# A change to a kernel

A Trainium2 kernel in raw Bass. Each change is traced through the code before it is run; then its result is given, and at the end why.

## The inputs

From the reference program:

~~~python
kernel_name = 'mk_gnn_resnorm_d2_gnn_r8_74b7f2'
~~~

The reference program's inputs, by name, type and shape:

~~~text
x: float32 [12500, 128]
src: int32 [400000]
dst: int32 [400000]
edge_attr_64: float32 [400000, 64]
L0_gnn_W1: float32 [128, 192]
L0_gnn_b1: float32 [128]
L0_gnn_W2: float32 [128, 128]
L0_gnn_b2: float32 [128]
L0_gnn_Wih: float32 [384, 128]
L0_gnn_bih: float32 [384]
L0_gnn_Whh: float32 [384, 128]
L0_gnn_bhh: float32 [384]
L1_gnn_weight: float32 [128, 128]
L1_gnn_root_weight: float32 [128, 128]
L1_gnn_bias: float32 [128]
~~~

## The kernel

This version passes the check below. Parts that the changes do not touch are left out, as marked.

~~~python
from contextlib import ExitStack
import concourse.bass as bass
from concourse import mybir
fp32 = mybir.dt.float32
fp16 = mybir.dt.float16
fp8 = mybir.dt.float8e3
int32 = mybir.dt.int32
ALU = mybir.AluOpType
ACT = mybir.ActivationFunctionType
AX = mybir.AxisListType
NODES, EDGES, D, DE = 12500, 400000, 128, 64
P = 128
TILES = EDGES // P
BT = 5
BLOCKS = TILES // BT
BE = BT * P
SEGW = 32
GN = 4
# ... lines 19 to 24 left out
W = NP // P
GR = P // GN
# ... lines 27 to 37 left out
WB = 7
# ... lines 39 to 52 left out
C, LOS = 49, 256
LH = LOS // 2
RW = 2 * C
NG = NP // 2
GB = 10
PAIRS = GB // 2
PH = 32
PT = 5
PN = PT * P
OPEN = 36
ITER = 18
TAIL = BLOCKS - OPEN - ITER * PH
ACC = 1792
# ... lines 66 to 69 left out
RING = 7
AR = 3
AG = 10 * PH * GB
BANK = (0, 1, 2, 0, 1)
# ... lines 74 to 76 left out
class Place:
# ... lines 78 to 80 left out
    def sb(self, name, shape, dt=fp32):
        return self.ctx.enter_context(self.nc.sbuf_tensor(self.prefix + name, shape, dt))
    def ps(self, name, cols=512):
        return self.ctx.enter_context(self.nc.psum_tensor(self.prefix + name, [P, cols], fp32))
    def sem(self, name):
        sem = self.ctx.enter_context(self.nc.semaphore(self.prefix + name))
        Place.taken.append(sem.num)
        return sem
    def sems(self, name, n):
        return [self.sem(f"{name}{k}") for k in range(n)]
class Shared:
    pass
def reach(eng, sem, value):
    if not isinstance(value, int) or value > 0:
        eng.wait_ge(sem, value)
class Step:
    def __init__(self, i, c, un=UN):
        self.i, self.c, self.un = i, c, un
    def times(self, n, plus=0):
        return self.i * (n * self.un) + (n * self.c + plus)
    def turn(self, ring, n, back=0):
        return self.i * (n * (self.un // ring)) + n * (self.c // ring + 1 - back)
    def back(self, n):
        return Step(self.i, self.c - n, self.un)
# ... lines 105 to 114 left out
def prologue(nc, h):
    NT = WB
    TC = NT * P
# ... lines 118 to 127 left out
    with ExitStack() as ctx:
        m = Place(nc, ctx, "prologue")
        xt = [m.sb(f"xt{k}", [D, TC]) for k in range(2)]
# ... lines 131 to 134 left out
        c1, lo = dst4[:].bitcast(fp32), src4[:].bitcast(fp32)
# ... lines 136 to 145 left out
        before, less, prev = m.sb("before", [C, LOS]), m.sb("less", [C, LOS]), m.sb("prev", [C, 1])
        first = m.sb("first", [C, P])
# ... lines 148 to 152 left out
        deg2 = h.deg_own
        rows, both = m.sb("rows", [P, 1]), m.sb("both", [P, 1])
# ... lines 155 to 168 left out
        xt_in, src_in, dst_in = m.sems("xt_in", 2), m.sem("src_in"), m.sem("dst_in")
# ... lines 170 to 174 left out
        split, onehots, counted = m.sem("split"), m.sem("onehots"), m.sem("counted")
# ... lines 176 to 237 left out
        def _(act):
# ... lines 239 to 249 left out
            def e_copy(n):
# ... lines 251 to 254 left out
                tiles = pair_tiles(n)
# ... lines 256 to 338 left out
        def _(dve):
# ... lines 340 to 408 left out
            def keys(q):
                n = len(quad_tiles(q)) * P
                cols = slice(q * 4 * P, q * 4 * P + n)
# ... lines 412 to 475 left out
        def _(pe):
# ... lines 477 to 492 left out
            def count(q):
                pe.wait_ge(onehots, q + 1)
                for t in range(SQ):
                    last = nc.tensor.matmul(psh[0:W, 0:P], oh_hi[q % 2][:, t, :], oh_lo[q % 2][:, t, :],
                                            start=(q == 0 and t == 0), stop=(q == 3 and t == SQ - 1))
                last.then_inc(counted, 1)
# ... lines 499 to 560 left out
class Phase:
    def __init__(self, i, p, tiles=PT, col=0):
        self.i, self.p, self.tiles, self.col = i, p, tiles, col
    def n(self, per, plus=0):
        return self.i * per + (self.p * per + plus)
YR = 5
# ... lines 567 to 575 stand in the diff
    return list(range(first, first + table.get(k, 0)))
def strips_of(k, p):
# ... lines 578 to 584 stand in the diff
def block_loop(eng, body):
    for c in range(OPEN):
        body(Step(0, c))
    for c in range(OPEN, BLOCKS):
        p, k = divmod(c - OPEN, PH)
        body(Step(0, c), k, Phase(0, p))
def stream(nc, h):
    with ExitStack() as ctx:
        m = Place(nc, ctx, "stream")
        acc = m.sb("acc", [P, ACC])
# ... lines 595 to 601 left out
        col1 = [m.sb(f"col1{k}", [P, GB, LOS], fp16) for k in range(2)]
        a_sb = [m.sb(f"a_sb{k}", [P, PAIRS, 2 * LOS], fp8) for k in range(AR)]
        xt, xq = m.sb("xt", [D, PN]), m.sb("xq", [P, PT, D])
        deg2 = m.sb("deg2", [2, PN])
        rz, nn = m.sb("rz", [P, PT, 2 * D]), m.sb("nn", [P, PT, D])
        df, vb = m.sb("df", [P, PT, D]), m.sb("vb", [P, PT, D])
        st, mv = m.sb("st", [P, PT, 6]), m.sb("mv", [P, PT, 2])
        var, std, rstd = m.sb("var", [P, PT]), m.sb("std", [P, PT]), m.sb("rstd", [P, PT])
        tt = xb = m.sb("xb", [P, PT, D])
# ... lines 611 to 617 stand in the diff
        oo = [yg[x][:, 0:4, :] for x in (2, 3)]
        pair = [hid[x][:, 0:4, :] for x in range(2)]
        fst, fmv = m.sb("fst", [P, 4, 6]), [m.sb(f"fmv{k}", [P, 4, 2]) for k in range(2)]
        fstd, frstd, fmid = [[m.sb(f"{x}{k}", [P, 4]) for k in range(2)] for x in ("fstd", "frstd", "fmid")]
        tiny = m.sb("tiny", [P, 1])
        pse2 = m.ps("pse", 1024)
        pse = [pse2[:, 512 * k:512 * (k + 1)] for k in range(2)]
        psa4 = m.ps("psa", 2048)
        psa = [psa4[:, 512 * k:512 * (k + 1)] for k in range(3)]
        psw = [m.ps(f"psw{k}") for k in range(2)]
# ... lines 628 to 638 stand in the diff
        seg1_ready, agg_done = m.sem("seg1_ready"), m.sem("agg_done")
        twin_ready, hot_ready, a_done, a_out = m.sem("twin_ready"), m.sem("hot_ready"), m.sem("a_done"), m.sem("a_out")
        ea_ready, cleared, rolled = m.sem("ea_ready"), m.sem("cleared"), m.sem("rolled")
        xt_in, deg_in, ones_set = m.sem("xt_in"), m.sem("deg_in"), m.sem("ones_set")
        xq_turned, xq_ready, g_done, rz_ready = m.sem("xq_turned"), m.sem("xq_ready"), m.sem("g_done"), m.sem("rz_ready")
        rh_done, t_ready, n_ready, mix = m.sem("rh_done"), m.sem("t_ready"), m.sem("n_ready"), m.sem("mix")
# ... lines 645 to 651 stand in the diff
        deg_summed, deg_total, told = m.sem("deg_summed"), m.sem("deg_total"), m.sem("told")
        fstats, fstd_ready, frstd_ready = m.sem("fstats"), m.sem("fstd_ready"), m.sem("frstd_ready")
        out_ready, out_stored = m.sem("out_ready"), m.sems("out_stored", 2)
        block = ctx.enter_context(nc.Block())
        LAST = [Phase(0, ITER), Phase(0, ITER + 1, 3, PN)]
        QP = (C + 1) // 2
        def strips_in(q):
            return range(2 * q, min(2 * q + 2, C))
        def sub(q):
            return 2 * len(strips_in(q))
        @block.sync
        def _(sp):
            def load_idx(s, n):
                k = s.c // (PH // 2) % 2
                if s.c >= PH:
                    for x in range(YR):
                        b = s.back(PH // 2 + 1 + x)
                        sp.wait_ge(gathered[b.c % YR], b.turn(YR, 16 * BT))
                sp.dma_start(idx[k][:, 0:n, :], h.src_idx[bass.ds(s.times(1), n)].rearrange("b p t -> p b t")).then_inc(idx_in[k], 16)
            def load_phase(ph):
                n = ph.tiles * P
                sp.wait_ge(g_done, ph.n(PT, 1))
                sp.dma_start(xt[:, 0:n], h.xT[:, bass.ds(ph.n(PN), n)]).then_inc(xt_in, 16)
                sp.dma_start(deg2[0:1, 0:n], h.deg[:, bass.ds(ph.n(PN), n)]).then_inc(deg_in, 16)
            def load_strip(ph, c, to, arrived):
                n, at = ph.tiles * (P // 2), ph.n(PN // 2)
                for e in range(2):
                    sp.dma_start(to[e::2, 0:ph.tiles, :].bitcast(fp16),
                                 h.A[at // AG][e * C + c:e * C + c + 1, at % AG * LH:(at % AG + n) * LH].rearrange("a (t g l) -> (a g) t l", g=64, l=LH)
                                 ).then_inc(arrived, 16)
            def store_r(ph):
                n = ph.tiles * P
# ... lines 684 to 700 stand in the diff
                        if c >= RING:
                            sp.wait_ge(strip_done, ph.n(C, c - RING + 1))
# ... lines 703 to 736 stand in the diff
                if s.c < AHEAD:
                    return
                if s.c % (PH // 2) == 0:
                    pool.wait_ge(idx_in[s.c // (PH // 2) % 2], s.turn(PH, 16))
# ... lines 741 to 748 left out
            def load_r(q):
                if q >= 3:
                    pool.wait_ge(o_ready, 4 * (q - 2))
                for p in (ITER, ITER + 1):
                    if q == p * PN // (2 * LOS):
                        pool.wait_ge(r_stored, 16 * (p + 1) + 1)
                pool.dma_start(rr[q % 3][:, 0:sub(q), :], h.r[2 * q * LOS:(2 * q * LOS + sub(q) * P), :].rearrange("(e p) f -> p e f", p=P)).then_inc(r_in[q % 3], 16)
            pool.wait_ge(relu_done, BLOCKS)
            pool.wait_ge(r_stored, 16 * ITER + 1)
# ... lines 758 to 760 left out
        def _(act):
            def store_a(s):
                act.wait_ge(a_out, s.times(PAIRS, PAIRS))
                at = s.c * GB
                act.dma_start(h.A[at // AG][:, at % AG * LH:(at % AG + GB) * LH],
                              a_sb[s.c % AR][0:RW].rearrange("p g l -> p (g l)").bitcast(fp16)).then_inc(a_stored[s.c % AR], 16)
# ... lines 767 to 794 stand in the diff
                act.wait_ge(t_ready, ph.n(PT, T))
                nc.scalar.activation(nn[:, 0:T], tt[:, 0:T], ACT.Tanh).then_inc(n_ready, 1)
            def root_of_variance(ph):
                T = ph.tiles
                act.wait_ge(var_ready, ph.n(1, 1))
                nc.scalar.activation(std[:, 0:T], var[:, 0:T], ACT.Sqrt).then_inc(std_ready, 1)
            def high_half(ph):
                T = ph.tiles
                act.wait_ge(xb_ready, ph.n(1, 1))
                if not ph.col:
# ... lines 805 to 835 stand in the diff
            keep_x(LAST[1])
            act.wait_ge(ones_set, 6)
            def keep_degrees(q):
                act.wait_ge(prod_done, strips_in(q)[-1] + 1)
                n = len(strips_in(q))
                nc.scalar.copy(degs[:, 4 * q:4 * q + 2 * n].rearrange("p (c e) -> p c e", e=2),
# ... lines 842 to 872 left out
        def _(dve):
            V = nc.vector
            regs = [dve.alloc_register(f"place{k}") for k in range(8)]
            seg_at = []
# ... lines 877 to 879 left out
            def add_segment(s, at):
                dve.wait_ge(e_done, s.times(2, 4 if s.c < BLOCKS - 1 else 3))
                reach(dve, agg_done, s.times(1))
                V.tensor_tensor(acc[:, bass.ds(at, SEGW)], acc[:, bass.ds(at, SEGW)], pse[1][:, 2 * D:2 * D + SEGW],
                                ALU.add).then_inc(agg_done, 1)
            def add_gathered(s, half):
                lo, hi = ((0, 3), (3, BT))[half]
                dve.wait_ge(e_done, s.times(2, half + 1))
                if half == 0:
                    dve.wait_ge(gathered[s.c % YR], s.turn(YR, 16 * BT))
                V.tensor_tensor(yg[s.c % YR][:, lo:hi, :], pse[half][:, 0:(hi - lo) * D].rearrange("p (t d) -> p t d", d=D),
                                yg[s.c % YR][:, lo:hi, :], ALU.add).then_inc(sum_done, 1)
            def twins(s):
                w = twin[s.c % 2]
                V.tensor_copy(w[:], h.keys[:, :, bass.ds(s.times(GB), GB)].unsqueeze(3).broadcast_to([P, 2, GB, 2])
                              ).then_inc(twin_ready, 1)
# ... lines 896 to 899 left out
            def rows(s):
                dve.wait_ge(twin_ready, s.times(1, 1))
                reach(dve, a_done, s.times(PAIRS, -PAIRS))
                V.tensor_tensor(row1[s.c % 2][:].rearrange("p g (a b) -> p g a b", b=2), paired(RW, GB),
                                twin_of(s, 0, 0, GB, RW), ALU.is_equal)
            def cols(s, half):
                lo, hi = ((0, 6), (6, GB))[half]
                V.tensor_tensor(col1[s.c % 2][:, lo:hi, :].rearrange("p g (a b) -> p g a b", b=2), paired(LOS, hi - lo),
                                twin_of(s, 1, lo, hi, LOS), ALU.is_equal).then_inc(hot_ready, 1)
# ... lines 909 to 916 left out
            def candidate(ph, t):
# ... lines 918 to 921 left out
                V.tensor_tensor(tt[:, t, :], tt[:, t, :], w[:, 0:D], ALU.add).then_inc(t_ready, 1)
            def blend(ph):
                T = ph.tiles
                dve.wait_ge(n_ready, ph.n(1, 1))
                V.tensor_tensor(df[:, 0:T], xq[:, 0:T], nn[:, 0:T], ALU.subtract).then_inc(mix, 1)
                dve.wait_ge(mix, ph.n(3, 1))
                V.tensor_tensor(df[:, 0:T], df[:, 0:T], rz[:, 0:T, D:], ALU.mult).then_inc(mix, 1)
                V.tensor_tensor(nn[:, 0:T], nn[:, 0:T], xq[:, 0:T], ALU.add).then_inc(mix, 1)
                dve.wait_ge(mix, ph.n(3, 3))
                V.tensor_tensor(vb[:, 0:T], df[:, 0:T], nn[:, 0:T], ALU.add).then_inc(v_done, 1)
# ... lines 932 to 934 left out
                dve.wait_ge(stats, ph.n(2 * PT, T))
                for t in range(T):
                    V.bn_aggr(mv[:, t, :], st[:, t, :]).then_inc(stats, 1)
                dve.wait_ge(stats, ph.n(2 * PT, 2 * T))
                V.tensor_scalar(var[:, 0:T], mv[:, 0:T, 1], EPS, None, ALU.add).then_inc(var_ready, 1)
            def centre(ph):
                T = ph.tiles
                dve.wait_ge(std_ready, ph.n(1, 1))
                V.reciprocal(rstd[:, 0:T], std[:, 0:T]).then_inc(rstd_ready, 1)
                dve.wait_ge(rstd_ready, ph.n(1, 1))
                dve.wait_ge(xtb_ready, ph.n(1, 1))
                for t in range(T):
                    last = V.tensor_scalar(xb[:, t, :], vb[:, t, :], mv[:, t, 0:1], rstd[:, t:t + 1],
                                           ALU.subtract, ALU.mult)
                last.then_inc(xb_ready, 1)
            def gate_work(k, ph):
# ... lines 951 to 962 stand in the diff
                V.scalar_tensor_tensor(zz[:, 0:T, 1, 0:D - 1], xb[:, 0:T, 0:D - 1], SCALE, zz[:, 0:T, 0, 0:D - 1], ALU.mult,
                                       ALU.subtract).then_inc(z_ready, 1)
            def root_sum(ph):
                T = ph.tiles
                dve.wait_ge(r_done, ph.n(1, 1))
                dve.wait_ge(r_stored, ph.n(16, 1))
                for lo in range(0, T, 4):
                    hi = min(lo + 4, T)
                    last = V.tensor_tensor(rb[:, lo:hi, :], root_bank(ph)[lo // 4][:, 0:(hi - lo) * D].rearrange("p (t d) -> p t d", d=D),
                                           tall(h.bias_b[:], hi - lo), ALU.add)
                last.then_inc(r_ready, 1)
            def roll(ph):
                dve.wait_ge(g_done, ph.n(PT, PT + 1))
                dve.wait_ge(agg_done, ph.n(PH, OPEN + PH - 1))
                V.tensor_copy(acc[:, 0:PN], acc[:, PN:2 * PN]).then_inc(rolled, 1)
                dve.wait_ge(rolled, ph.n(3, 1))
                V.tensor_copy(acc[:, PN:ACC - PN], acc[:, 2 * PN:ACC]).then_inc(rolled, 1)
                dve.wait_ge(rolled, ph.n(3, 2))
                V.memset(acc[:, ACC - PN:], 0.0).then_inc(rolled, 1)
                dve.wait_ge(rolled, ph.n(3, 3))
            def body(s, k=None, ph=None):
# ... lines 984 to 991 left out
                units = units_of(k, ph.p) if k is not None else []
                done = {n: u // 2 for n, u in enumerate(units) if u % 2}
                def add_at(*slots):
                    for n in slots:
                        if n in done:
                            add_strip(ph, done[n])
                if k == 0:
                    dve.wait_ge(cleared, 5)
# ... lines 1000 to 1032 stand in the diff
                    roll(ph)
            V.memset(acc[:], 0.0).then_inc(cleared, 1)
            for k in range(2):
# ... lines 1036 to 1039 left out
            V.memset(deg2[:], 1.0).then_inc(ones_set, 1)
# ... lines 1041 to 1044 left out
            V.tensor_copy(ramp_bank[:, 0:LOS // 2], h.iota_lo[:, 0:LOS].bitcast(fp32)).then_inc(ramp_set, 1)
            dve.wait_ge(ramp_set, 1)
            twins(Step(0, 0))
            rows(Step(0, 0))
            for x in range(2):
                cols(Step(0, 0), x)
# ... lines 1051 to 1071 stand in the diff
                                last_bank[c % 4][:, 0:LOS], ALU.add).then_inc(strip_added, 1)
            def count(q):
                dve.wait_ge(degs_kept, q + 1)
                V.tensor_scalar(inv[q % 2][:, 0:sub(q)], degs[:, 4 * q:4 * q + sub(q)], 1.0, SCALE, ALU.max, ALU.mult).then_inc(inv_max, 1)
# ... lines 1076 to 1078 left out
            def output(q):
# ... lines 1080 to 1082 left out
                for x in range(sub(q)):
                    V.scalar_tensor_tensor(oo[q % 2][:, x, :], made[:, 2 * (q % 2) + x // 2, x % 2 * (D + 1):x % 2 * (D + 1) + D],
                                           inv[q % 2][:, x:x + 1], rr[q % 3][:, x, :], ALU.mult, ALU.add).then_inc(o_ready, 1)
# ... lines 1086 to 1125 left out
        def _(pe):
# ... lines 1127 to 1135 left out
            def edge_product(s, half):
                lo, hi = ((0, 3), (3, BT))[half]
# ... lines 1138 to 1142 left out
            def counts(s, j):
                if j in (0, 3):
                    pe.wait_ge(hot_ready, s.times(2, 1 if j == 0 else 2))
                reach(pe, a_out, s.times(PAIRS, SPENT[j]))
                for e in range(2):
                    last = nc.tensor.matmul(psa[BANK[j]][0:RW, e * LOS:(e + 1) * LOS], row1[s.c % 2][:, 2 * j + e, :],
                                            col1[s.c % 2][:, 2 * j + e, :], start=True, stop=True)
                last.then_inc(a_done, 1)
            def accumulate(bank, zz, tiles, lo, hi, first=True, final=True):
                for n in range(lo, hi):
                    last = nc.tensor.matmul(bank[:, 0:LOS], zz[:, n // 2, n % 2, :], tiles[:, n // 2, :],
                                            start=(first and n == 0), stop=(final and n == hi - 1))
                return last
            def unit(ph, u):
                c, e = u // 2, u % 2
# ... lines 1158 to 1164 stand in the diff
                        pe.wait_ge(strip_added, ph.n(C, c - 1))
# ... lines 1166 to 1204 stand in the diff
                for t in range(ph.tiles):
# ... lines 1206 to 1250 stand in the diff
                nc.tensor.matmul(gate_bank(LAST[1], t)[:, 0:3 * D], acc[:, PN + t * P:PN + (t + 1) * P], h.wc[:], start=False,
                                 stop=True).then_inc(g_done, 1)
            def first_part(bank, c, final):
# ... lines 1254 to 1277 stand in the diff
                    pe.wait_ge(r_ready, ITER + 1)
                reach(pe, o_ready, 4 * (c // 2 - 1))
                for e in range(2):
                    last = nc.tensor.matmul(made[:, c % 4, e * (D + 1):(e + 1) * (D + 1)], sums[:, c * LOS + e * P:c * LOS + (e + 1) * P],
                                            h.wext[:], start=True, stop=True)
                last.then_inc(prod_done, 1)
            for c in range(C + 1):
# ... lines 1285 to 1290 stand in the diff
            pe.wait_ge(deg_summed, 1)
            nc.tensor.matmul(pse[0][0:1, 0:1], degsum[:], h.ones[:, 0:1], start=True, stop=True).then_inc(deg_total, 1)
def general(nc, h, layer):
    with ExitStack() as ctx:
# ... lines 1295 to 1304 left out
        pse = m.ps("pse", 1024)
# ... lines 1306 to 1419 left out
def recover(nc, h):
    BC = WB * P
    with ExitStack() as ctx:
        m = Place(nc, ctx, "recover")
        xt = [m.sb(f"gxt{k}", [D, BC]) for k in range(2)]
        xq = [m.sb(f"gxq{k}", [P, WB, D]) for k in range(2)]
        deg2 = [m.sb(f"deg2{k}", [2, BC]) for k in range(2)]
        ag = [m.sb(f"ag{k}", [D, WB, P]) for k in range(2)]
        rz = [m.sb(f"rz{k}", [P, WB, 2 * D]) for k in range(2)]
# ... lines 1429 to 1435 left out
        xt_in, xq_in, deg_in = m.sems("gxt_in", 2), m.sems("gxq_in", 2), m.sems("deg_in", 2)
        ones_set, ag_ready, g_done, rz_ready = m.sem("ones_set"), m.sem("ag_ready"), m.sem("g_done"), m.sem("rz_ready")
        rh_done, t_ready, n_ready = m.sem("rh_done"), m.sem("t_ready"), m.sem("n_ready")
# ... lines 1439 to 1441 left out
        xb, xtb, rb, base = xq, ag, tt, nn
# ... lines 1443 to 1445 left out
        turned, xtb_ready, r_done, rb_ready = m.sem("turned"), m.sem("xtb_ready"), m.sem("r_done"), m.sem("rb_ready")
        r_stored, x_stored, base_ready = m.sems("r_stored", 2), m.sems("x_stored", 2), m.sem("base_ready")
# ... lines 1448 to 1454 left out
        def _(sp):
            with unsorted(sp):
                def gate():
# ... lines 1458 to 1468 left out
                def norm():
                    def store_r(s):
                        k = s.c % 2
                        sp.wait_ge(rb_ready, s.times(1, 1))
                        for d in range(GN):
                            sp.dma_start(h.r.rearrange("(g w d) f -> d g w f", w=W, d=GN)[d, :, bass.ds(s.times(WB), WB), :],
                                         rb[k][d * GR:(d + 1) * GR]).then_inc(r_stored[k], 16)
# ... lines 1476 to 1492 left out
        def _(pool):
            with unsorted(pool):
                def gate():
                    agg = h.agg[:].rearrange("f (g w d) -> f w d g", w=W, d=GN)
                    def body(s):
                        reach(pool, g_done, s.times(WB, -WB))
                        nc.gpsimd.tensor_copy(ag[s.c % 2][:].rearrange("f w (d g) -> f w d g", d=GN),
                                              agg[:, bass.ds(s.times(WB), WB)]).then_inc(ag_ready, 1)
                    batch_loop(pool, body)
# ... lines 1502 to 1512 left out
        def _(act):
            with unsorted(act):
                def gate():
# ... lines 1516 to 1545 left out
        def _(dve):
            with unsorted(dve):
                def gate():
# ... lines 1549 to 1620 left out
        def _(pe):
            with unsorted(pe):
                def gate():
# ... lines 1624 to 1673 left out
class Chunk(Step):
    def __init__(self, i, c):
        super().__init__(i, c, 2)
    def back(self, n):
        return Chunk(self.i, self.c - n)
# ... lines 1679 to 1693 left out
        last = nc.tensor.matmul(f.ps[k][0:SM, j * D:(j + 1) * D], f.mean[k][:, j * SM:(j + 1) * SM], h.weight[:],
                                start=True, stop=True)
# ... lines 1696 to 1785 left out
        h.whh, h.wc = m.sb("whh", [D, 3 * D]), m.sb("wc", [D, 3 * D])
        h.weight, h.root, h.root1 = m.sb("weight", [D, D]), m.sb("root", [D, D]), m.sb("root1", [D, D])
        h.bias_b, h.bias2 = m.sb("bias_b", [P, D]), m.sb("bias2", [2, 4 * D])
        h.ident, h.ones, h.ones16 = m.sb("ident", [P, P]), m.sb("ones", [P, P]), m.sb("ones16", [P, P], fp16)
# ... lines 1790 to 1828 left out
    tiles = padded.reshape(GR, W, GN, D).transpose(2, 0, 1, 3).reshape(P, W, D)
# ... lines 1830 to 1854 left out
~~~

## The check

Each version is built for the chip and then run in the instruction-level simulator with its race detector on. The run must end, and the outputs must be finite and agree with the reference within bounds. A version can fail by a data race, a semaphore race, a deadlock, NaN or inf, wrong values, a read of memory that it has not written, or a refusal by the build. The simulator fills memory that was never written with NaN and refuses most reads of bytes that still belong to an earlier tile. The race detector takes semaphore waits and drains, with what follows from them, as order. Queue order serves between TensorE's matmuls and transposes, except in the row-tile case below; on another engine it does not order a compute instruction's write after an earlier compute instruction's read, whatever the distance. It also counts as data races, when nothing orders them, two engines on one PSUM bank and 32-partition quadrant, reads included; two matmuls from different row tiles of one tiling mode into one bank and quadrant; and two Pool instructions in which different Q7 cores both read or both write the same 16 partitions, the cores being counted from each operand's start partition. A wait on an engine's compute instruction covers its earlier compute instructions. Most reads of SBUF or PSUM bytes last written under another tensor's name are refused, padding included.

## Change 1, to the kernel above

~~~diff
--- before.py
+++ after.py
@@ -567,9 +567,17 @@
 UNITS = {k: 5 for k in range(12, PH)}
 UNITS[PH - 1] = UNITS[PH - 11] = 4
 assert sum(UNITS.values()) == TS
-LAST_UNITS = {8: 5, 9: 5, 10: 5, 11: 5, 12: 6}
+LAST_UNITS = {5: 4, 6: 4, 7: 6, 8: 6, 9: 4, 10: 3, 11: 3, 12: 6}
 STREAMED = sum(LAST_UNITS.values()) // 2
-EARLY = STREAMED + 11
+EARLY = STREAMED + 12
+LATE_FROM, LATE_EACH = 6, 3
+LATE_RING = LATE_EACH * (TAIL - LATE_FROM)
+TWICE = range(8, 8 + 2 * TAIL, 2)
+assert STREAMED * 2 == sum(LAST_UNITS.values()) and (EARLY - STREAMED) % 4 == 0 and TWICE[-1] < OPEN - 1
+def counted(c):
+    first = c + sum(x < c for x in TWICE)
+    return range(min(first, BLOCKS), min(first + 1 + (c in TWICE), BLOCKS))
+assert counted(BLOCKS - TAIL - 1)[-1] == BLOCKS - 1 and not counted(BLOCKS - TAIL)
 def units_of(k, p):
     table = UNITS if p < ITER else LAST_UNITS
     first = sum(table[x] for x in table if x < k)
@@ -578,7 +586,7 @@
     return [u // 2 for u in units_of(k, p) if u % 2 == 0]
 def gates_at(k, ph):
     if ph.p == ITER:
-        return {3: [0, 1], 4: [2, 3], 5: [4]}.get(k, [])
+        return {0: [0, 1], 1: [2, 3], 2: [4]}.get(k, [])
     return [k - 3] if 3 <= k < 3 + ph.tiles else []
 def uses(x, n):
     return (n + AR - 1 - x) // AR
@@ -611,7 +619,7 @@
         xtb, rb = m.sb("xtb", [D, PT, P]), m.sb("rb", [P, PT, D])
         z = [m.sb("z0", [P, PT, 2, D], fp16), m.sb("z1", [P, 3, 2, D], fp16)]
         strip = [m.sb(f"strip{k}", [P, PT, LOS], fp8) for k in range(RING)]
-        late = [m.sb(f"late{k}", [P, 3, LOS], fp8) for k in range(RING)]
+        late = [m.sb(f"late{k}", [P, 3, LOS], fp8) for k in range(LATE_RING)]
         degs, degsum = m.sb("degs", [P, TS]), m.sb("degsum", [P, 1])
         inv = [m.sb(f"inv{k}", [P, 4]) for k in range(2)]
         rr = [yg[x][:, 0:4, :] for x in (0, 1, 4)]
@@ -628,11 +636,15 @@
         ramp_bank = psa4[:, 1536:2048]
         ramp = ramp_bank[:, 0:LOS // 2].bitcast(fp16)
         last_bank = [pse[0], pse[1], psw[1], psw[0]]
+        early_bank = [pse[0], pse[1], psw[1], ramp_bank]
+        last_xq = ramp_bank[:, LOS // 2:]
         made = psa4[:].rearrange("p (c x) -> p c x", x=512)
         def root_bank(ph):
             return psa if ph.p == ITER else psw
+        def turn_bank(ph):
+            return psa if ph.p == ITER else psw
         def gate_bank(ph, t):
-            return (psa[2], psw[1], ramp_bank)[t] if ph.col else psw[t % 2]
+            return psa[t % 3] if ph.p >= ITER else psw[t % 2]
         gathered = h.gathered + m.sems("gathered_more", YR - 4)
         idx_in, ea_in, a_stored = h.idx_in, h.ea_in, m.sems("a_stored", AR)
         e_done, sum_done, relu_done = m.sem("e_done"), m.sem("sum_done"), m.sem("relu_done")
@@ -645,7 +657,7 @@
         v_done, stats, var_ready, std_ready = m.sem("v_done"), m.sem("stats"), m.sem("var_ready"), m.sem("std_ready")
         rstd_ready, xb_ready, hi_ready, z_ready = m.sem("rstd_ready"), m.sem("xb_ready"), m.sem("hi_ready"), m.sem("z_ready")
         x_turned, xtb_ready, r_done, r_ready = m.sem("x_turned"), m.sem("xtb_ready"), m.sem("r_done"), m.sem("r_ready")
-        r_stored, strip_in, late_in = m.sem("r_stored"), m.sems("strip_in", RING), m.sems("late_in", RING)
+        r_stored, strip_in, late_in = m.sem("r_stored"), m.sems("strip_in", RING), m.sems("late_in", LATE_RING)
         strip_done, strip_added, ramp_set = m.sem("strip_done"), m.sem("strip_added"), m.sem("ramp_set")
         r_in, inv_max, inv_ready, fmid_ready = m.sems("r_in", 3), m.sem("inv_max"), m.sem("inv_ready"), m.sem("fmid_ready")
         prod_done, degs_kept, o_ready = m.sem("prod_done"), m.sem("degs_kept"), m.sem("o_ready")
@@ -684,17 +696,19 @@
                 sp.wait_ge(r_ready, ph.n(1, 1))
                 sp.dma_start(h.r[bass.ds(ph.n(PN), n), :].rearrange("(t p) f -> p t f", p=P), rb[:, 0:ph.tiles]).then_inc(r_stored, 16)
             def body(s, k=None, ph=None):
-                if k == 0:
+                if k == 0 and ph.p < ITER:
                     load_phase(ph)
+                if k == PH - 2 and ph.p == ITER - 1:
+                    load_phase(LAST[0])
                 if s.c % (PH // 2) == 8 and s.c > PH // 2:
                     load_idx(s.back(-8), min(PH // 2, BLOCKS - s.c - 8))
                 reach(sp, e_done, s.times(2, -2))
                 if s.c >= 2:
                     sp.dma_start(ea[s.c % 2][0:DE], h.ea_blocks[bass.ds(s.times(1), 1)]).then_inc(ea_in[s.c % 2], 16)
-                if k == (9 if ph and ph.p < ITER else 6):
+                if k == (9 if ph and ph.p < ITER else 3):
                     for x in range(AR):
                         sp.wait_ge(a_stored[x], 16 * uses(x, PH * (ph.p + 1)))
-                if k == 8 and ph.p == ITER:
+                if k == 4 and ph.p == ITER:
                     load_phase(LAST[1])
                 if k is not None:
                     for c in strips_of(k + 1, ph.p):
@@ -703,34 +717,37 @@
                         elif c == 0:
                             reach(sp, strip_done, ph.n(C))
                         load_strip(ph, c, strip[c % RING], strip_in[c % RING])
-                if k == 3 and ph.p:
+                if k is not None and ph.p and k == (3 if ph.p < ITER else 5):
                     store_r(Phase(0, ph.p - 1))
+                if k is not None and ph.p == ITER:
+                    if k == LATE_FROM:
+                        for x in range(AR):
+                            sp.wait_ge(a_stored[x], 16 * uses(x, BLOCKS))
+                    if k >= LATE_FROM:
+                        for c in range(LATE_EACH * (k - LATE_FROM), LATE_EACH * (k - LATE_FROM + 1)):
+                            load_late(c)
+                    if k == 9:
+                        store_r(ph)
+            def load_late(c):
+                if c >= LATE_RING:
+                    sp.wait_ge(strip_done, ITER * C + EARLY + c - LATE_RING + 1)
+                load_strip(LAST[1], c, late[c % LATE_RING], late_in[c % LATE_RING])
             sp.sem_inc(r_stored, 1)
             sp.wait_ge(ones_set, 1)
             sp.wait_ge(h.deg_stored, 16)
             block_loop(sp, body)
-            def load_late(c):
-                if c >= RING:
-                    sp.wait_ge(strip_done, ITER * C + EARLY + c - RING + 1)
-                load_strip(LAST[1], c, late[c % RING], late_in[c % RING])
             def load_last(c):
                 before = c - RING + 1
                 sp.wait_ge(strip_done, ITER * C + (before if before <= EARLY else EARLY + before))
                 load_strip(LAST[0], c, strip[c % RING], strip_in[c % RING])
-            for c in range(STREAMED, STREAMED + RING):
+            for c in range(STREAMED, EARLY + RING):
                 load_last(c)
-            for x in range(AR):
-                sp.wait_ge(a_stored[x], 16 * uses(x, BLOCKS))
-            for c in range(RING):
+            for c in range(LATE_RING, C):
                 load_late(c)
-            store_r(LAST[0])
-            for c in range(STREAMED + RING, EARLY + RING):
+                if c == LATE_RING + 3:
+                    store_r(LAST[1])
+            for c in range(EARLY + RING, C):
                 load_last(c)
-            store_r(LAST[1])
-            for c in range(RING, C):
-                load_late(c)
-                if EARLY + RING <= c:
-                    load_last(c)
         @block.gpsimd
         def _(pool):
             def body(s, k=None, ph=None):
@@ -767,28 +784,36 @@
             def relu(s):
                 act.wait_ge(sum_done, s.times(2, 2))
                 nc.scalar.activation(hid[s.c % 2][:], yg[s.c % YR][:], ACT.Relu).then_inc(relu_done, 1)
+            def keep_nodes(ph):
+                T = ph.tiles
+                act.wait_ge(xq_turned, ph.n(1, 1))
+                for lo in range(0, T, 4):
+                    hi = min(lo + 4, T)
+                    bank = last_xq if ph.col else psw[lo // 4]
+                    last = nc.scalar.copy(xq[:, lo:hi, :], bank[:, 0:(hi - lo) * D].rearrange("p (t d) -> p t d", d=D))
+                last.then_inc(xq_ready, 1)
+            def sigmoid(ph, t):
+                act.wait_ge(g_done, ph.n(PT, t + 2))
+                nc.scalar.activation(rz[:, t, :], gate_bank(ph, t)[:, D:3 * D], ACT.Sigmoid).then_inc(rz_ready, 1)
             def gate_work(k, ph):
-                T = ph.tiles
-                if k == 2:
-                    act.wait_ge(xq_turned, ph.n(1, 1))
-                    for lo in range(0, T, 4):
-                        hi = min(lo + 4, T)
-                        last = nc.scalar.copy(xq[:, lo:hi, :], psw[lo // 4][:, 0:(hi - lo) * D].rearrange("p (t d) -> p t d", d=D))
-                    last.then_inc(xq_ready, 1)
+                if k == 0 and ph.p:
+                    keep_x(Phase(0, ph.p - 1))
+                if k == (2 if ph.p < ITER else 1):
+                    keep_nodes(ph)
                 for t in gates_at(k, ph):
-                    act.wait_ge(g_done, ph.n(PT, t + 2))
-                    nc.scalar.activation(rz[:, t, :], gate_bank(ph, t)[:, D:3 * D], ACT.Sigmoid).then_inc(rz_ready, 1)
-                if k == 0 and ph.p and not ph.col:
-                    keep_x(Phase(0, ph.p - 1))
-                if k == 7 and ph.p == ITER:
+                    sigmoid(ph, t)
+                if k == 4 and ph.p == ITER:
                     high_half(ph)
+                if k == 5 and ph.p == ITER:
                     keep_x(ph)
+                if k == 8 and ph.p == ITER:
+                    keep_nodes(LAST[1])
             def keep_x(ph):
                 T = ph.tiles
                 act.wait_ge(x_turned, ph.n(1, 1))
                 for lo in range(0, T, 4):
                     hi = min(lo + 4, T)
-                    last = nc.scalar.copy(xtb[:, lo:hi, :], psw[lo // 4][:, 0:(hi - lo) * P].rearrange("p (t d) -> p t d", d=P))
+                    last = nc.scalar.copy(xtb[:, lo:hi, :], turn_bank(ph)[lo // 4][:, 0:(hi - lo) * P].rearrange("p (t d) -> p t d", d=P))
                 last.then_inc(xtb_ready, 1)
             def squash(ph):
                 T = ph.tiles
@@ -805,31 +830,37 @@
                     reach(act, strip_done, ph.n(C))
                 nc.scalar.activation(z[1 if ph.col else 0][:, 0:T, 0, 0:D - 1], xb[:, 0:T, 0:D - 1], ACT.Copy, scale=SCALE).then_inc(hi_ready, 1)
             def early_gate_work(k, ph):
-                if k == (9 if ph.p < ITER else 6):
+                if k == (9 if ph.p < ITER else 3):
                     squash(ph)
-                if k == (10 if ph.p < ITER else 7):
+                if k == (10 if ph.p < ITER else 4):
                     root_of_variance(ph)
                 if k == 11 and ph.p < ITER:
                     high_half(ph)
             def body(s, k=None, ph=None):
-                if s.c >= AR:
-                    act.wait_ge(a_stored[s.c % AR], s.turn(AR, 16, 1))
-                for j in range(PAIRS):
-                    act.wait_ge(a_done, s.times(PAIRS, j + 1))
-                    nc.scalar.copy(a_sb[s.c % AR][0:RW, j, :], psa[BANK[j]][0:RW, :], saturate=False).then_inc(a_out, 1)
-                    if j == 1 and s.c >= 1:
-                        store_a(s.back(1))
-                    if j == 1 and k is not None:
-                        early_gate_work(k, ph)
-                    if j == 3:
-                        relu(s)
+                for n in counted(s.c):
+                    a = Step(0, n)
+                    if n >= AR:
+                        act.wait_ge(a_stored[n % AR], a.turn(AR, 16, 1))
+                    for j in range(PAIRS):
+                        act.wait_ge(a_done, a.times(PAIRS, j + 1))
+                        nc.scalar.copy(a_sb[n % AR][0:RW, j, :], psa[BANK[j]][0:RW, :], saturate=False).then_inc(a_out, 1)
+                        if j == 1 and n >= 1:
+                            store_a(a.back(1))
+                        if j == 1 and k is not None:
+                            early_gate_work(k, ph)
+                        if j == 3 and n == counted(s.c)[0]:
+                            relu(s)
+                if not counted(s.c):
+                    if k == 0:
+                        store_a(Step(0, BLOCKS - 1))
+                    early_gate_work(k, ph)
+                    relu(s)
                 if k is not None:
                     gate_work(k, ph)
             act.sem_inc(xtb_ready, 1)
             block_loop(act, body)
-            store_a(Step(0, BLOCKS - 1))
-            for k in range(2, 6):
-                gate_work(k, LAST[1])
+            for t in range(LAST[1].tiles):
+                sigmoid(LAST[1], t)
             squash(LAST[1])
             root_of_variance(LAST[1])
             high_half(LAST[1])
@@ -951,12 +982,14 @@
                 if ph.p < ITER:
                     for t in gates_at(k - 1, ph):
                         candidate(ph, t)
-                if k == (9 if ph.p < ITER else 6):
+                if ph.p and k == (1 if ph.p < ITER else 3):
+                    root_sum(Phase(0, ph.p - 1))
+                if k == (9 if ph.p < ITER else 3):
                     blend(ph)
                 if k == 10 and ph.p < ITER:
                     centre(ph)
-                if k == 1 and ph.p:
-                    root_sum(Phase(0, ph.p - 1))
+                if k == 7 and ph.p == ITER:
+                    root_sum(ph)
             def low_half(ph):
                 T, zz = ph.tiles, z[1 if ph.col else 0]
                 dve.wait_ge(hi_ready, ph.n(1, 1))
@@ -1000,33 +1033,44 @@
                 if k is not None and ph.p == ITER:
                     for t in gates_at(k - 1, ph):
                         candidate(ph, t)
-                    if k == 8:
+                    if k == 5:
                         low_half(ph)
-                nxt = s.back(-1)
-                more = s.c < BLOCKS - 1
+                ahead = [Step(0, n) for n in counted(s.c + 1)] if s.c < BLOCKS - 1 else []
+                twice = s.c in TWICE
+                def second_sums():
+                    add_gathered(s, 1)
+                    if s.c >= 1:
+                        add_segment(s.back(1), seg_at[x])
                 add_gathered(s, 0)
                 if s.c < 4:
                     V.memset(sums[:, s.c * (NP // 4):(s.c + 1) * (NP // 4)], 0.0).then_inc(cleared, 1)
-                if more:
-                    twins(nxt)
+                if ahead and not twice:
+                    twins(ahead[0])
                 segment_hot(s)
                 add_at(0)
-                if more:
-                    rows(nxt)
+                if twice:
+                    second_sums()
+                    twins(ahead[0])
+                if ahead:
+                    rows(ahead[0])
                 add_at(1)
-                if more:
-                    cols(nxt, 0)
-                add_gathered(s, 1)
-                if s.c >= 1:
-                    add_segment(s.back(1), seg_at[x])
+                if ahead:
+                    cols(ahead[0], 0)
+                if not twice:
+                    second_sums()
                 if k == 11 and ph.p < ITER:
                     low_half(ph)
-                if k == 7 and ph.p == ITER:
+                if k == 4 and ph.p == ITER:
                     centre(ph)
                 add_at(2)
-                if more:
+                if ahead:
+                    cols(ahead[0], 1)
+                add_at(3, 4, 5)
+                for nxt in ahead[1:]:
+                    twins(nxt)
+                    rows(nxt)
+                    cols(nxt, 0)
                     cols(nxt, 1)
-                add_at(3, 4, 5)
                 if k is not None:
                     gate_work(k, ph)
                 if k == PH - 1:
@@ -1051,21 +1095,20 @@
             dve.wait_ge(cleared, 1)
             block_loop(dve, body)
             add_segment(Step(0, BLOCKS - 1), seg_at[TAIL % 8])
-            root_sum(LAST[0])
             def add_early(lo, hi):
                 for c in range(lo, hi):
                     dve.wait_ge(strip_done, ITER * C + c + 1)
                     V.tensor_tensor(sums[:, c * LOS:(c + 1) * LOS], sums[:, c * LOS:(c + 1) * LOS],
-                                    pse[c % 2][:, 0:LOS], ALU.add).then_inc(strip_added, 1)
+                                    early_bank[(c - STREAMED) % 4][:, 0:LOS], ALU.add).then_inc(strip_added, 1)
             for t in range(LAST[1].tiles):
                 candidate(LAST[1], t)
-            add_early(STREAMED, STREAMED + 3)
+            add_early(STREAMED, STREAMED + 2)
             blend(LAST[1])
-            add_early(STREAMED + 3, STREAMED + 7)
+            add_early(STREAMED + 2, STREAMED + 5)
             centre(LAST[1])
-            add_early(STREAMED + 7, STREAMED + 9)
+            add_early(STREAMED + 5, STREAMED + 7)
             low_half(LAST[1])
-            add_early(STREAMED + 9, EARLY)
+            add_early(STREAMED + 7, EARLY)
             def add_last(c):
                 dve.wait_ge(strip_done, ITER * C + EARLY + c + 1)
                 V.tensor_tensor(sums[:, c * LOS:(c + 1) * LOS], sums[:, c * LOS:(c + 1) * LOS],
@@ -1158,7 +1201,7 @@
                 if u == 0:
                     pe.wait_ge(z_ready, ph.n(1, 1))
                     if ph.p == ITER:
-                        pe.wait_ge(xtb_ready, ph.n(1, 2))
+                        pe.wait_ge(r_ready, ITER)
                 if e == 0:
                     pe.wait_ge(strip_in[c % RING], ph.n(32 * (C // RING), 32 * (c // RING + 1)))
                     if c >= 2:
@@ -1166,39 +1209,58 @@
                 last = accumulate(psw[c % 2], z[0], strip[c % RING], PT * e, PT * (e + 1), True, e == 1)
                 if e:
                     last.then_inc(strip_done, 1)
+            def turn_nodes(ph):
+                pe.wait_ge(xt_in, ph.n(16, 16))
+                for t in range(ph.tiles):
+                    bank = last_xq if ph.col else psw[t // 4]
+                    last = nc.tensor.transpose(bank[:, t % 4 * D:(t % 4 + 1) * D], xt[:, t * P:(t + 1) * P], h.ident[:])
+                last.then_inc(xq_turned, 1)
+            def gate(ph, t):
+                w, back = gate_bank(ph, t), 2 if ph.p < ITER else 3
+                if t == 0:
+                    pe.wait_ge(xt_in, ph.n(16, 16))
+                    pe.wait_ge(deg_in, ph.n(16, 16))
+                    pe.wait_ge(agg_done, ph.n(PH, OPEN))
+                    if ph.p < ITER:
+                        pe.wait_ge(xq_ready, ph.n(1, 1))
+                    else:
+                        pe.wait_ge(a_out, BLOCKS * PAIRS)
+                if t >= back:
+                    pe.wait_ge(t_ready, ph.n(PT, t - back + 1))
+                nc.tensor.matmul(w[:], deg2[:, t * P:(t + 1) * P], h.bias2[:], start=True, stop=False)
+                nc.tensor.matmul(w[:, 0:3 * D], acc[:, t * P:(t + 1) * P], h.wc[:], start=False, stop=False)
+                nc.tensor.matmul(w[:, D:], xt[:, t * P:(t + 1) * P], h.whh[:], start=False,
+                                 stop=True).then_inc(g_done, 1)
             def gate_work(k, ph):
-                T = ph.tiles
-                if k == 2:
-                    pe.wait_ge(xt_in, ph.n(16, 16))
-                    reach(pe, strip_added, ph.n(C) if not ph.col else ITER * C + STREAMED)
-                    reach(pe, r_ready, ph.n(1) if not ph.col else ITER)
-                    for t in range(T):
-                        last = nc.tensor.transpose(psw[t // 4][:, t % 4 * D:(t % 4 + 1) * D],
-                                                   xt[:, t * P:(t + 1) * P], h.ident[:])
-                    last.then_inc(xq_turned, 1)
-                for t in gates_at(k, ph):
-                    w = gate_bank(ph, t)
-                    if t == 0:
-                        pe.wait_ge(deg_in, ph.n(16, 16))
-                        pe.wait_ge(agg_done, ph.n(PH, OPEN))
-                        pe.wait_ge(xq_ready, ph.n(1, 1))
-                    if t >= 2:
-                        pe.wait_ge(t_ready, ph.n(PT, t - 1))
-                    nc.tensor.matmul(w[:], deg2[:, t * P:(t + 1) * P], h.bias2[:], start=True, stop=False)
-                    nc.tensor.matmul(w[:, 0:3 * D], acc[:, ph.col + t * P:ph.col + (t + 1) * P], h.wc[:], start=False, stop=False)
-                    nc.tensor.matmul(w[:, D:], xt[:, t * P:(t + 1) * P], h.whh[:], start=False,
-                                     stop=True).then_inc(g_done, 1)
-                if k == 0 and ph.p and not ph.col:
+                if k == 0 and ph.p:
                     reach(pe, strip_added, ph.n(C))
                     turn_x(Phase(0, ph.p - 1))
-                if k == 1 and ph.p and not ph.col:
+                if k == 1 and 0 < ph.p < ITER:
                     root_product(Phase(0, ph.p - 1))
-                if k == 7 and ph.p == ITER:
+                if k == 1 and ph.p == ITER:
+                    pe.wait_ge(xtb_ready, ITER + 1)
+                    turn_nodes(ph)
+                if k == 2 and ph.p == ITER:
+                    pe.wait_ge(xq_ready, ph.n(1, 1))
+                    root_product(Phase(0, ph.p - 1))
+                if k == 2 and ph.p < ITER:
+                    reach(pe, strip_added, ph.n(C))
+                    reach(pe, r_ready, ph.n(1))
+                    turn_nodes(ph)
+                for t in gates_at(k, ph):
+                    gate(ph, t)
+                if k == 5 and ph.p == ITER:
                     turn_x(ph)
+                if k == 6 and ph.p == ITER:
+                    root_product(ph)
+                if k == 8 and ph.p == ITER:
+                    turn_nodes(LAST[1])
+                if 9 <= k < 9 + LAST[1].tiles and ph.p == ITER:
+                    node_part(k - 9)
             def turn_x(ph):
                 pe.wait_ge(xb_ready, ph.n(1, 1))
                 for t in range(ph.tiles):
-                    last = nc.tensor.transpose(psw[t // 4][:, t % 4 * P:(t % 4 + 1) * P], xb[:, t, :], h.ident[:])
+                    last = nc.tensor.transpose(turn_bank(ph)[t // 4][:, t % 4 * P:(t % 4 + 1) * P], xb[:, t, :], h.ident[:])
                 last.then_inc(x_turned, 1)
             def root_product(ph):
                 pe.wait_ge(xtb_ready, ph.n(1, 2))
@@ -1206,45 +1268,48 @@
                     last = nc.tensor.matmul(root_bank(ph)[t // 4][:, t % 4 * D:(t % 4 + 1) * D], xtb[:, t, :], h.root1[:],
                                             start=True, stop=True)
                 last.then_inc(r_done, 1)
+            def node_part(t):
+                w = gate_bank(LAST[1], t)
+                if t == 0:
+                    pe.wait_ge(deg_in, LAST[1].n(16, 16))
+                    pe.wait_ge(r_ready, ITER + 1)
+                nc.tensor.matmul(w[:], deg2[:, t * P:(t + 1) * P], h.bias2[:], start=True, stop=False)
+                nc.tensor.matmul(w[:, D:], xt[:, t * P:(t + 1) * P], h.whh[:], start=False, stop=False)
             def body(s, k=None, ph=None):
                 units = units_of(k, ph.p) if k is not None else []
                 def next_unit():
                     if units:
                         unit(ph, units.pop(0))
+                order = [Step(0, n) for n in counted(s.c)]
+                def count(*pairs):
+                    for j in pairs:
+                        if order:
+                            counts(order[0], j)
                 pe.wait_ge(ea_in[s.c % 2], s.turn(2, 16))
                 edge_product(s, 0)
-                counts(s, 0)
+                count(0)
                 next_unit()
-                counts(s, 1)
+                count(1)
                 next_unit()
-                counts(s, 2)
+                count(2)
                 if s.c >= 1:
                     segment(s.back(1))
                 edge_product(s, 1)
                 next_unit()
-                counts(s, 3)
+                count(3)
                 next_unit()
-                counts(s, 4)
+                count(4)
                 next_unit()
                 next_unit()
+                if len(order) > 1:
+                    for j in range(PAIRS):
+                        counts(order[1], j)
                 if k is not None:
                     gate_work(k, ph)
             pe.sem_inc(g_done, 1)
             pe.wait_ge(ea_ready, 4)
             pe.wait_ge(ones_set, 5)
             block_loop(pe, body)
-            gate_work(2, LAST[1])
-            def node_part(t):
-                w = gate_bank(LAST[1], t)
-                nc.tensor.matmul(w[:], deg2[:, t * P:(t + 1) * P], h.bias2[:], start=True, stop=False)
-                nc.tensor.matmul(w[:, D:], xt[:, t * P:(t + 1) * P], h.whh[:], start=False, stop=False)
-            pe.wait_ge(deg_in, LAST[1].n(16, 16))
-            pe.wait_ge(a_out, BLOCKS * PAIRS)
-            for t in (0, 1):
-                node_part(t)
-            root_product(LAST[0])
-            pe.wait_ge(seg1_ready, BLOCKS)
-            node_part(2)
             segment(Step(0, BLOCKS - 1)).then_inc(e_done, 1)
             pe.wait_ge(agg_done, BLOCKS)
             for t in range(3):
@@ -1254,24 +1319,28 @@
                 pe.wait_ge(strip_in[c % RING], 32 * (C // RING) * ITER + 32 * (c // RING + 1))
                 return accumulate(bank, z[0], strip[c % RING], 0, 2 * PT, True, final)
             for c in range(STREAMED, EARLY):
-                if c >= STREAMED + 2:
-                    pe.wait_ge(strip_added, ITER * C + c - 1)
-                first_part(pse[c % 2], c, True).then_inc(strip_done, 1)
-            turn_x(LAST[1])
+                if c == STREAMED + 2:
+                    pe.wait_ge(strip_added, ITER * C + STREAMED)
+                if c == STREAMED + 3:
+                    pe.wait_ge(xq_ready, ITER + 2)
+                    pe.wait_ge(seg1_ready, BLOCKS)
+                if c >= STREAMED + 4:
+                    pe.wait_ge(strip_added, ITER * C + c - 3)
+                first_part(early_bank[(c - STREAMED) % 4], c, True).then_inc(strip_done, 1)
             def last_unit(c):
                 bank = last_bank[c % 4]
                 if c == 0:
                     pe.wait_ge(z_ready, ITER + 2)
-                if c < 2:
-                    pe.wait_ge(strip_added, ITER * C + EARLY - 1 + (c + EARLY) % 2)
+                if c < 3:
+                    pe.wait_ge(strip_added, ITER * C + EARLY + c - 3)
                 if c == 3:
                     pe.wait_ge(r_ready, ITER + 2)
                 if c >= 4:
                     pe.wait_ge(strip_added, ITER * C + EARLY + c - 3)
                 if c >= EARLY:
                     first_part(bank, c, False)
-                pe.wait_ge(late_in[c % RING], 32 * (c // RING + 1))
-                accumulate(bank, z[1], late[c % RING], 0, 6, c < EARLY, True).then_inc(strip_done, 1)
+                pe.wait_ge(late_in[c % LATE_RING], 32 * (c // LATE_RING + 1))
+                accumulate(bank, z[1], late[c % LATE_RING], 0, 6, c < EARLY, True).then_inc(strip_done, 1)
             def product(c):
                 pe.wait_ge(strip_added, ITER * C + EARLY + c + 1)
                 if c == 0:
@@ -1285,6 +1354,8 @@
                 if c < C:
                     last_unit(c)
                 if c == 0:
+                    turn_x(LAST[1])
+                if c == 1:
                     root_product(LAST[1])
                 if c >= 1:
                     product(c - 1)
~~~

### Trace

1. Hunks in order.
- Constants: `LAST_UNITS`, `STREAMED`, `EARLY`, `LATE_RING`, `TWICE`, `counted`.
- `gates_at`: last-phase gates move to k=0..2.
- `late` and `late_in` grow to `LATE_RING`.
- Banks: new `early_bank`, `last_xq` (columns 128..511 of `ramp_bank`) and `turn_bank`; `gate_bank` uses psa from ITER on.
- SP: `load_phase(LAST[0])` moves to k == PH - 2 of the phase before; `store_r(LAST[0])` and the first `load_late` calls move into the last phase.
- ACT: `keep_nodes` and `sigmoid` split out; double counts; LAST[1]'s nodes kept at k=8.
- DVE: `root_sum`, `blend` and `centre` earlier; `ahead` lists; new early banks.
- PE: `turn_nodes`, `gate` and `node_part` placed inside the last phase; double counts; new waits in the tail.

2. Constants. TILES=3125, BLOCKS=625 and TAIL=625-36-576=13. The units sum to 4+4+6+6+4+3+3+6=36, so STREAMED=18 and EARLY=30, with 12%4=0. LATE_RING=3*7=21. TWICE is 8,10,..,32 (13 values), and 32<35. counted(8)=[8,9], counted(9)=[10], counted(10)=[11,12], counted(32)=[44,45], counted(33)=[46], counted(611)=[624], counted(612)=[]. Every block is counted once and the asserts hold.

3. Does doubling overwrite row1, col1 or twin? At s=7, DVE makes 8, then 9. `rows(9)` waits a_done >= 40, which is the counts of blocks 0..7, and PE body 7 gives them. At s=8, `rows(10)` waits 45, block 8's counts. ACT's n=8 meets `relu(8)` at j==3, which needs sum_done 18. `second_sums()` runs before `rows` when `twice`, so there is no cycle. twins(10) rewrites twin[0], read by cols(8,*). `rows(9)` waited twin_ready 10, which covers twins(9) and everything before it on DVE. The middle trip s=32 has `rows(46)` waiting 225, block 44's counts, made in PE body 32. ACT's a_sb slot for n=9 needs store 6, issued at n=7. These orders hold.

4. A's stores against strip loads. `store_a(624)` is issued at k=0. SP waits `uses(x, BLOCKS)` at k=6 before the late loads, and `uses(x, 608)` at k=3 before the first strip load at k=4. Phase 18 reads the groups of blocks 576..607, all covered.

5. Last-phase psw. turn_x(17) at k=0 is read by keep_x(17). turn_nodes at k=1 waits `xtb_ready, ITER + 1` = 19, which is the preset 1 plus 18 copies. root_product(17) at k=2 waits xq_ready 19. root_sum is at k=3, and unit 0 waits r_ready 18. Each reader finishes before the next writer.

6. Last-phase psa. Gates wait a_out 3125. t=3 reuses psa[0] after t_ready 91, which candidate(0) gives at the top of DVE k=1. t=4 waits 92. squash at ACT k=3 wants t_ready 95, from candidate(4) at the top of DVE k=3; relu comes after it and there is no cycle. turn_x(18) waits xb_ready 19, and root_product(18) waits xtb_ready 20. node_part(0) waits r_ready 19, from root_sum(18) at k=7. xb is also tt: candidate(18,0) depends on a gate issued after turn_x(17), so the transpose has already read it.

7. Units and strips. k=7 has units 8..13 and k=12 has 30..35, six at most, against six `next_unit()` calls. SP at k=7 loads strips 7,8,9, waiting up to three strip_done, met in k=6. k=11 loads 15..17, waiting 11. `add_at` covers slots 0..5. This holds.

8. Tail. Strip 20 goes to psw[1] after strip_added 18, strip 22 to pse[0] after 19. last_unit(0),(1),(2) wait 27, 28 and 29, matching strips 26, 27 and 28 in the same banks. turn_x(LAST[1]) uses psw[0], and c=3 waits r_ready 20. SP's late 21 waits last_unit(0); late 48 waits last_unit(27); load_last(37) waits last_unit(30), whose strip 30 is already loaded. There is no cycle.

9. Space. late grows by 14*768 = 10752 bytes per partition. The total cannot be formed from the printed lines.

10. `ramp_bank` is the one place where the new code mixes users. `turn_nodes(LAST[1])` at k=8 (block 620) writes last_xq, and ACT's `keep_nodes(LAST[1])` at k=8 reads it. Does DVE still read that bank? The ramp sits in `ramp_bank[:, 0:LOS // 2]`. The last `cols`, block 624, are made at s=610, and a_out 3125 covers them. `segment_hot` runs through block 624, but its body is left out. The removed lines show what it depends on: `pe.wait_ge(seg1_ready, BLOCKS)` stood directly before `node_part(2)`, the only part then in ramp_bank, although a_out had already been waited for. The new tail repeats that wait at c==STREAMED+3, again exactly where ramp_bank is written. That points to segment_hot comparing with ramp in this PSUM bank.

11. Taking that reading, is PE's write ordered with it? In body 620, unit 18 (c=9) waits strip_added for strips 0..7. Strip 7 is added by `add_at(1)` after segment_hot(620), so hot 620 is over before turn_nodes. segment_hot(621) follows add_gathered(621,0), which waits on an e_done issued after turn_nodes. The PE write is therefore ordered on both sides.

12. Is ACT's read ordered with hot 621? keep_nodes waits only `xq_turned`, and signals xq_ready. Its printed waiters are root_product(17), with an earlier value, the p<ITER gates, and PE at STREAMED+3. DVE body 621 waits `e_done` for edge_product(621,0) and `gathered`. The printed lines of edge_product's surroundings depend on ea_in, and nothing there waits for ACT after relu(620). node_part(0) waits r_ready, already given at k=7. So ACT reading columns 128..511 and DVE reading columns 0..127 of one bank, on all quadrants, can coincide. The Trainium skill's PSUM page says two different engines on one bank and quadrant collide even when both only read and the columns are disjoint. The check counts that as a race.

13. Other operands are legal. The transposes write fp32 into PSUM within one bank (128+384=512 columns), ACT reads PSUM into SBUF, and node_part keeps a group open in its own psa bank while nothing else uses that bank. Semaphore totals agree: xt_in 320, and g_done 97..99 for the last sigmoids.

14. Weighing. Counts, ring slots and waits close everywhere traced. The open fault is ACT's keep_nodes(LAST[1]) against DVE's segment_hot(621) in ramp_bank. It rests on the left-out body of segment_hot reading the ramp, as the seg1_ready wait implies. The forecast is a data race by PSUM bank; space is the lesser doubt.

Verdict before the run: it fails with a data race (chance of passing: 37 in 100).

### Result

The version failed with a data race.

~~~text
PsumBankConflict: PSUM bank conflict (core 0): DVE READ(stream_psa) and the earlier Activation READ(stream_psa) both use PSUM bank 5, partitions 0-31, and nothing orders them: the earlier instruction is Activation instruction #4672 and engine DVE is only synchronized with Activation instructions through #4670.
Prior Instruction I-26538 : ACT TensorCopy wait:S[stream_xq_turned]>=20 out=[dt.float32@stream_xq_set:[[640, 128], [1, 384]]] in=[dt.float32@stream_psa_set+1664:[[2048, 128], [1, 384]]]  update:S[stream_xq_ready]++1
Current Instruction I-43665 : DVE TensorTensor wait:S[stream_e_done]>=1242 out=[dt.float32@stream_seg11_set:[[160, 128], [1, 160]]] in=[dt.float16@seg_key_set+3105:[[3125, 128], [1, 5], [0, 32]], dt.float16@stream_psa_set+3072:[[4096, 128], [0, 5], [1, 32]]] op=AluOpType.is_equal  update:S[stream_seg1_ready]++1
~~~

## Trying a fix

Step 12 found it. Bank 5 is `ramp_bank`; Activation's read at +1664 is `keep_nodes(LAST[1])` from `last_xq`, DVE's at +3072 fp16 is the ramp. Key offset 3105 = 5*621 names `segment_hot(621)`. DVE needs `xq_ready` 20 before it, at k=9.

~~~diff
--- before.py
+++ after.py
@@ -1036,4 +1036,6 @@
                     if k == 5:
                         low_half(ph)
+                    if k == 9:
+                        dve.wait_ge(xq_ready, ITER + 2)
                 ahead = [Step(0, n) for n in counted(s.c + 1)] if s.c < BLOCKS - 1 else []
                 twice = s.c in TWICE
~~~

The wait stands ahead of `segment_hot(621)`, and 20 counts the last `keep_nodes`, so later ramp reads follow it too. That copy needs `turn_nodes` in PE body 620 and `relu(620)`, neither of which needs DVE body 621, so no cycle appears. No space is added. The main doubt is the part the stopped run never reached: node parts in `psa`, the new early banks, the late ring and left-out tail lines. Chance of passing: 77 in 100.

The patched version stopped with an error in the simulator.

~~~text
RuntimeError: Attempt to update semaphore #171 stream_fstd_ready but uncleared and last updated by prologue_own_step
~~~

### A second try, on top of the first

The run shows the first fault gone: the stop is now at an update of `fstd_ready`, which the earlier race hid. Semaphore 171 was last updated as the prologue's `own_step` and never cleared; the change enlarges `late_in` from RING=7 to LATE_RING=21, so the stream allocates 14 more semaphores. The allocator and clearing lines are left out; likely the extra ones push the last names onto prologue numbers. Restoring seven gives every stream semaphore its old number, while the 21 buffers stay. But strips c and c+7 then share a semaphore, and both could be in flight: the later one's increments could fill the earlier one's wait. SP therefore has to see 32*(c // 7) before it issues strip c from 7 on. Each strip adds 2*16=32, so PE waits 32*(c // 7 + 1).

~~~diff
--- before.py
+++ after.py
@@ -658,5 +658,5 @@
         rstd_ready, xb_ready, hi_ready, z_ready = m.sem("rstd_ready"), m.sem("xb_ready"), m.sem("hi_ready"), m.sem("z_ready")
         x_turned, xtb_ready, r_done, r_ready = m.sem("x_turned"), m.sem("xtb_ready"), m.sem("r_done"), m.sem("r_ready")
-        r_stored, strip_in, late_in = m.sem("r_stored"), m.sems("strip_in", RING), m.sems("late_in", LATE_RING)
+        r_stored, strip_in, late_in = m.sem("r_stored"), m.sems("strip_in", RING), m.sems("late_in", RING)
         strip_done, strip_added, ramp_set = m.sem("strip_done"), m.sem("strip_added"), m.sem("ramp_set")
         r_in, inv_max, inv_ready, fmid_ready = m.sems("r_in", 3), m.sem("inv_max"), m.sem("inv_ready"), m.sem("fmid_ready")
@@ -732,5 +732,7 @@
                 if c >= LATE_RING:
                     sp.wait_ge(strip_done, ITER * C + EARLY + c - LATE_RING + 1)
-                load_strip(LAST[1], c, late[c % LATE_RING], late_in[c % LATE_RING])
+                if c >= RING:
+                    sp.wait_ge(late_in[c % RING], 32 * (c // RING))
+                load_strip(LAST[1], c, late[c % LATE_RING], late_in[c % RING])
             sp.sem_inc(r_stored, 1)
             sp.wait_ge(ones_set, 1)
@@ -1342,5 +1344,5 @@
                 if c >= EARLY:
                     first_part(bank, c, False)
-                pe.wait_ge(late_in[c % LATE_RING], 32 * (c // LATE_RING + 1))
+                pe.wait_ge(late_in[c % RING], 32 * (c // RING + 1))
                 accumulate(bank, z[1], late[c % LATE_RING], 0, 6, c < EARLY, True).then_inc(strip_done, 1)
             def product(c):
~~~

The stream's semaphore count returns to that of the passing kernel, so its numbering should too. The new SP waits depend only on DMAs already issued, so they add no cycle, and they order each shared semaphore's increments after those the PE wait counts. Buffer reuse still follows `strip_done`. The tail ran far enough to reach the final statistics, which leaves little untried beyond later outputs and values; a clearing rule in left-out lines is the remaining doubt. Chance of passing: 87 in 100.

The patched version passed the check.

The run confirms both repairs together; the patched version was not run on a chip. The `xq_ready` wait cures the race, giving up the overlap of Activation's copy with DVE body 621. Seven `late_in` semaphores keep the 21 buffers, but SP now waits for late strip c-7 to land. That the extra fourteen pushed `fstd_ready` onto the prologue's number is inferred, since the allocation and clearing lines are left out.

## Why change 1 failed

The first deciding rule is the check's bank rule, reads included. The PSUM page of the Trainium skill agrees: two engines on one bank and quadrant collide even when both read disjoint columns, raising an error and mostly giving wrong data. A chip run that overlaps them is harmed; no chip run is shown. Before change 1 these nodes were transposed into `psw`, and PE wrote `ramp_bank` only after `seg1_ready` reached BLOCKS.

The second rule, as the message puts it, is against an update under one name of a semaphore that is uncleared and was last updated under another. With `late_in` back at seven the stream asks for as many semaphores as the kernel that passed, and the error is gone. Sharing them is sound because SP's wait puts the increments of strip c after the ones that PE's wait for strip c-7 counts.

The trace in hindsight. The forecast was right on the first failure, and by the real cause. Step 12 decided it, with step 11 clearing PE's own write.

One detail in step 12 is false: "DVE reading columns 0..127". The printed operand is 32 fp16 elements, fp32 columns 0..15 of the bank; the conflict is unchanged. Two smaller slips decide nothing. Step 1 has `root_sum` move earlier, but `root_sum(17)` moves from k=1 to k=3, and only `root_sum(18)` comes earlier. Step 3 calls s=32 the middle trip, but it is the last value in `TWICE`.

Steps 10 to 12 rested on the left-out `segment_hot`, inferred from the `seg1_ready` wait; the message confirms its ramp read. Step 9's space doubt is settled: the version built and ran with `late` at 21 buffers. What the trace missed was the other thing that grew: step 1 lists `late_in` at LATE_RING, but no step counts the fourteen new semaphores, and the first patched run stopped on a reused one.

To carry over. When a change parks new data in the free columns of a PSUM bank that holds a constant, check every engine's access to the whole bank and quadrant. Order the new reader as well as the new writer against the constant's readers on other engines. When it deepens a ring, count its semaphores as well as its bytes.
